# A change to a kernel

A Trainium2 kernel in raw Bass. Each change is traced through the code before it is run; then its result is given, and at the end why.

## The inputs

From the reference program:

~~~python
kernel_name = 'mk_recurrent_d4_jaxref_r8_c0a422'
~~~

The reference program's inputs, by name, type and shape:

~~~text
L0_attn_hidden_states: float32 [2, 1024, 128]
L0_attn_w_q: float32 [32, 128]
L0_attn_w_k: float32 [32, 128]
L0_attn_w_v: float32 [32, 128]
L0_attn_w_o: float32 [128, 32]
L0_attn_gate: float32 [1]
L0_attn_memory: float32 [32, 32]
L0_attn_memory_norm: float32 [32]
L0_ffn_cond: float32 [4, 512, 64]
L0_ffn_mask: float32 [4, 512]
L0_ffn_W_shared: float32 [128, 128]
L0_ffn_W_expert: float32 [128, 128]
L0_ffn_W_gate: float32 [128, 7]
L0_ffn_bias: float32 [128]
L1_attn_W_in: float32 [128, 512]
L1_attn_b_in: float32 [512]
L1_attn_W_xp: float32 [256, 64]
L1_attn_b_xp: float32 [64]
L1_attn_W_dt: float32 [256, 128]
L1_attn_b_dt: float32 [128]
L1_attn_W_out: float32 [256, 128]
L1_attn_b_out: float32 [128]
L1_attn_A_log: float32 [64]
L1_attn_D: float32 [128]
L1_ffn_norm_weight: float32 [128]
L1_ffn_router_w: float32 [8, 128]
L1_ffn_sw1: float32 [128, 512]
L1_ffn_sb1: float32 [512]
L1_ffn_sw2: float32 [512, 128]
L1_ffn_sb2: float32 [128]
L1_ffn_ew1: float32 [8, 128, 512]
L1_ffn_eb1: float32 [8, 512]
L1_ffn_ew2: float32 [8, 512, 128]
L1_ffn_eb2: float32 [8, 128]
L2_attn_w_G: float32 [8, 4, 128]
L2_attn_b_G: float32 [8, 4]
L2_attn_w_K: float32 [8, 64, 128]
L2_attn_w_V: float32 [8, 64, 128]
L2_attn_w_Q: float32 [8, 64, 128]
L2_attn_w_O: float32 [512, 128]
L2_attn_init_K_rec: float32 [4, 32, 64]
L2_attn_init_V_rec: float32 [4, 32, 64]
L2_ffn_W_r: float32 [128, 128]
L2_ffn_W_k: float32 [128, 128]
L2_ffn_W_v: float32 [128, 128]
L2_ffn_mu_r: float32 [128]
L2_ffn_mu_k: float32 [128]
L3_attn_w_qkv: float32 [192, 128]
L3_attn_w_out: float32 [128, 64]
L3_attn_b_out: float32 [128]
L3_ffn_router_w: float32 [16, 128]
L3_ffn_router_bias: float32 [16]
L3_ffn_up_proj: float32 [16, 128, 64]
L3_ffn_gate_proj: float32 [16, 128, 64]
L3_ffn_down_proj: float32 [16, 64, 128]
L3_ffn_sh_gate: float32 [128, 128]
L3_ffn_sh_up: float32 [128, 128]
L3_ffn_sh_down: float32 [128, 128]
~~~

## The kernel

This version passes the check below. Parts that the changes do not touch are left out, as marked.

~~~python
from contextlib import ExitStack
import numpy as np
import concourse.bass as bass
from concourse import mybir
ALU = mybir.AluOpType
ACT = mybir.ActivationFunctionType
AX = mybir.AxisListType
F32 = mybir.dt.float32
BF16 = mybir.dt.bfloat16
U32 = mybir.dt.uint32
B, T, D = 2, 1024, 128
P = 128
GT = 512
G = T // GT
CT = 128
C = GT // CT
DM = 32
EPS_MEM = 1e-6
EPS = 1e-5
EPS_RMS = 1e-8
NGATE = 7
KVG = 2 * DM + NGATE
ST = 64
E1, H1 = 8, 512
SB = 4
NBLK = 2 * T // P + E1 - 1
NSB = -(-NBLK // SB)
# ... lines 28 to 32 left out
HJ = H1 // P
NH, NE, L, DK = 8, 4, 32, 64
# ... lines 35 to 57 left out
EXP_TANH = "exp_and_others"
# ... lines 59 to 61 left out
PACK0 = [("wqk", 2 * DM), ("wkvg", KVG), ("wsh", D), ("wex", D), ("bias", 1), ("mnorm", DM),
         ("gate", 1)]
SMALL0 = [("mem", DM + 1), ("wo", D)]
PACK1 = [("win", 512), ("wdt", 2 * D), ("wxp", 2 * ST), ("wout", 2 * D), ("rw", E1), ("sw1", H1), ("sw2", HJ * D)]
BIAS1 = [("bin", 4), ("bdt", 1), ("bout", 1), ("dskip", 1), ("wn", 1), ("sb1", HJ), ("sb2", 1), ("eb1", E1 * HJ)]
SMALL1 = [("alog", 1), ("bxp", 1)]
# ... lines 68 to 90 left out
def columns(pack):
    at, out = 0, {}
    for name, n in pack:
        out[name] = (at, at + n)
        at += n
    return out, at
class Steps:
    def __init__(self, sem, batch, reached):
        self.sem, self.batch, self.count, self.reached = sem, batch, 0, reached
    def step(self, *milestone, by=1):
        self.count += by
        if milestone:
            self.reached[(self.batch,) + milestone] = (self.sem.name, self.count)
        return self.sem, by
class Names:
    def __init__(self, table, now):
        self.table, self.now = table, now
# ... lines 108 to 111 left out
def four_layers(nc, known, x_in, cf, cb, p0, s0, p1, b1, s1, eb2, ew1, ew2, p2, bg, p3, wout3, out):
    everything = {}
    with ExitStack() as ctx:
        def sb(name, shape, dt=F32):
            return ctx.enter_context(nc.sbuf_tensor(name, shape, dt))
        sems = {}
        def sem(name):
            sems[name] = ctx.enter_context(nc.semaphore(name))
            return sems[name]
        def at_of(b, *milestone):
            name, value = known[(b,) + milestone] if known else ("stores", 16)
            return sems[name], value
        def packed(tile, pack):
# ... lines 125 to 132 stand in the diff
        w1s = sb("w1s", [P, 2])
        w_ew2 = sb("w_ew2", [P, E1 * H1])
        seeded = w_ew2[:, 0:C * NE * 4 * (L + 1)].rearrange("p (c e b t) -> p c e b t", c=C, e=NE, b=4)
        g2s = sb("g2s", [P, C * 16])
# ... lines 137 to 144 left out
        w2t = sb("w2", [P, columns(PACK2)[1]])
        w_bg = sb("w_bg", [P, 32])
        sum3 = sb("sum3", [P, 3, C * NE], BF16)
        sum_r = sb("sum_r", [P, C * NE])
# ... lines 149 to 156 stand in the diff
        constb = sb("constb", [P, columns(CONSTB)[1]], BF16)
        K, KB = packed(const, CONST), packed(constb, CONSTB)
        ident = K["ident"]
# ... lines 160 to 163 left out
        causal = K["causal"]
# ... lines 165 to 171 left out
        flag = sb("flag", [P, 4])
        half0 = sb("half0", [P, 1])
        half1 = sb("half1", [P, 8])
        neg_a = sb("neg_a", [P, 2])
        xs = sb("x", [P, B, T])
        xn_a = sb("xn_a", [P, T + 1])
        xn_b = sb("xn_b", [P, T])
        xn = [None, xn_b[:, :], xn_a[:, 1:T + 1], xn_b[:, :]]
        xn0 = [xn_a[:, 1:T + 1], xn_b[:, :]]
# ... lines 181 to 183 left out
        tz = sb("tz", [P, GT])
        room = sb("arena", [P, ROOM])
        used, ends = [0], []
        def take(shape, parts=P, dt=F32):
            n = int(np.prod(shape))
            words = n if dt == F32 or dt == U32 else (n + 1) // 2
            v = room[0:parts, used[0]:used[0] + words]
            used[0] += words
            ends.append(used[0])
            if dt != F32:
                v = v.bitcast(dt)
            names = "abcdef"[:len(shape)]
            if len(shape) == 1:
                return v
            return v.rearrange(f"p ({' '.join(names)}) -> p {' '.join(names)}", **dict(zip(names, shape)))
# ... lines 199 to 222 left out
        before = take([E1, 2 * C + 1])
# ... lines 224 to 232 left out
        bias = take([B, NBLK, HJ])
# ... lines 234 to 238 left out
        decay = take([T // 2])
# ... lines 240 to 243 left out
        ssum = take([2, GT])
# ... lines 245 to 272 stand in the diff
        prob = take([3, 4, L * NE])
# ... lines 274 to 324 left out
        banks = ctx.enter_context(nc.psum_tensor("bank", [P, 8, GT], F32))
        bank = [banks[:, i] for i in range(8)]
        ready = {n: sem(f"loaded_{n}") for n in ("norms", "input_0", "input_1", "input_2", "input_3", "first", "one", "experts", "blank", "two", "three")}
# ... lines 328 to 335 left out
        once_v, once_a = Steps(sem("once_vector"), 0, everything), Steps(sem("once_scalar"), 0, everything)
# ... lines 337 to 339 left out
        def gs(g):
            return slice(g * GT, (g + 1) * GT)
        def cs(c):
            return slice(c * CT, (c + 1) * CT)
        def hs(g):
            return slice(g * GT // 2, (g + 1) * GT // 2)
        def half_of(h):
            return slice(h * ST, (h + 1) * ST)
        def streams(makers, now):
            live = {}
            def advance(name):
# ... lines 351 to 354 left out
                next(live[name], None)
                now[:] = kept
            return advance
        with nc.Block() as block:
# ... lines 359 to 378 stand in the diff
                ov = out.rearrange("b p t -> (b p) t")
                for name, pieces in (
                        ("norms", ((const[:, 0:2 * P], cf[:, 0:2 * P]),)),
                        ("input_0", ((xs[:, 0, 0:GT], xv[0:P, 0:GT]),)),
# ... lines 383 to 389 stand in the diff
                    for dst, src in pieces:
                        sp.dma_start(dst, src).then_inc(ready[name], 16)
                sp.wait_ge(*at_of(0, "blank"))
                for n in range(B):
                    sp.dma_start(slots_in[n].rearrange("(b p) d -> p b d", p=P),
                                 work[:, 0:NBLK * P].rearrange("p (b d) -> p b d", d=P)).then_inc(ready["blank"], 16)
# ... lines 396 to 453 left out
            def _(pe):
# ... lines 455 to 457 left out
                def at(*m):
                    return at_of(now[1], *m)
                def step(*m):
                    growing.discard((now[1],) + m)
                    return prog["tensor", now[0], now[1]].step(*m)
                def fresh(ring, *job):
                    while True:
                        i = rings[ring][turn[ring] % 4]
                        turn[ring] += 1
                        if owner.get(i) not in growing:
                            break
                    emptied(i)
                    owner[i] = (now[1],) + job
                    if job[0] in ("ff", "s", "o3", "eo") or job[0:2] == ("xc", 1):
                        growing.add(owner[i])
                    reached[job + ("bank",)] = i
                    return bank[i]
# ... lines 475 to 486 left out
                def mm(o, lhsT, rhs, start=True, stop=True):
                    return nc.tensor.matmul(o, lhsT, rhs, start=start, stop=stop, skip_group_check=True)
# ... lines 489 to 491 left out
                def norm(l, g):
                    if l:
                        pe.wait_ge(*at("x", l, g))
                    mm(fresh("slow", "xc", l, g)[:], center[:], xs[:, now[1], gs(g)]).then_inc(*step("xc", l, g))
                def variance(l, g):
                    pe.wait_ge(*at("sq", l, g))
# ... lines 498 to 559 stand in the diff
                    yield
# ... lines 561 to 564 left out
                    if not now[1]:
                        pe.wait_ge(ready["two"], 32)
# ... lines 567 to 915 left out
                def layer3(g):
# ... lines 917 to 963 left out
                    for i in range(len(units) + 2):
# ... lines 965 to 968 left out
                        if i == 2:
                            ob = fresh("slow", "o3", g)
                            ff = fresh("slow", "ff", 3, g)
# ... lines 972 to 1004 left out
                pe.wait_ge(ready["norms"], 16)
                for n in range(B):
                    now[1] = n
                    for g in range(G):
                        pe.wait_ge(ready[f"input_{n * G + g}"], 16)
                        norm(0, g)
                for n in range(B):
# ... lines 1012 to 1021 stand in the diff
                    advance(name)
# ... lines 1023 to 1036 left out
            def _(act):
                now = [0, 0]
                reached = Names(everything, now)
                def at(*m):
                    return at_of(now[1], *m)
                def held(*job):
                    return known.get((now[1],) + job + ("bank",), 0)
                def psum(*job):
                    return bank[held(*job)]
                def step(*m):
                    return prog["scalar", now[0], now[1]].step(*m)
                def after(*needs):
                    s = s_now()
                    if not s.count and now[0]:
                        s = prog["scalar", now[0] - 1, now[1]]
                    if s.count:
                        act.wait_ge(s.sem, s.count)
                    for m in needs:
                        act.wait_ge(*at(*m))
                def fn(o, i, f, bias=0.0, scale=1.0, **kw):
                    return nc.scalar.activation(o, i, f, bias=bias, scale=scale, **kw)
# ... lines 1058 to 1087 left out
                def norm0():
# ... lines 1089 to 1097 left out
                    def powers0(n, g):
                        now[1] = n
                        act.wait_ge(*at("var", 0, g, "read"))
                        fn(rs0[n][:, g], rs0[n][:, g], ACT.Exp, scale=-0.5).then_inc(*step("rs", 0, g))
# ... lines 1102 to 1105 left out
                    powers0(0, 1)
                    logs0(1, 1)
# ... lines 1108 to 1144 stand in the diff
                    nc.scalar.preload_act_table_set(LN_EXP)
                    yield
                    for g in range(G):
                        act.wait_ge(*at("var", 1, g))
                        fn(sq[:, g], psum("var", 1, g)[:], ACT.Ln, bias=EPS * EPS_RMS, scale=1 + EPS_RMS).then_inc(
# ... lines 1150 to 1162 left out
                    fn(pr[:], psum("rt1")[:, 0:2 * C * E1].rearrange("p (c k) -> p c k", k=E1), ACT.Exp,
                       scale=-1.0).then_inc(*step("rt1", "read"))
# ... lines 1165 to 1366 left out
                    def gated():
                        after(("r2", g))
                        fn(tr[:], psum("r2", g)[:], ACT.Tanh, scale=0.5).then_inc(*step("r2", g, "read"))
                        after(("k2", g))
                        fn(kr[:], psum("k2", g)[:], ACT.Relu).then_inc(*step("k2", g, "read"))
                        after()
                        fn(kr[:], kr[:], ACT.Square).then_inc(*step("kr", g))
# ... lines 1374 to 1455 left out
                def layer3(g):
# ... lines 1457 to 1482 left out
                    for i in range(len(units) + 2):
# ... lines 1484 to 1507 left out
                        if i >= 7 and g == 0:
                            next(ahead, None)
                        if i == len(units):
                            after(("ob3", g))
                            fn(o3[:, g], psum("ob3", g)[0:DK], ACT.Copy).then_inc(*step("o3_s", g))
# ... lines 1513 to 1519 stand in the diff
                now[:] = [4, 0]
# ... lines 1521 to 1533 left out
            def _(dve):
# ... lines 1535 to 1537 left out
                def at(*m):
                    return at_of(now[1], *m)
                def held(*job):
                    return known.get((now[1],) + job + ("bank",), 0)
                def psum(*job):
                    return bank[held(*job)]
                def step(*m):
                    return prog["vector", now[0], now[1]].step(*m)
                def after(*needs):
                    s = prog["vector", now[0], now[1]]
                    if not s.count and now[0]:
                        s = prog["vector", now[0] - 1, now[1]]
                    if s.count:
                        dve.wait_ge(s.sem, s.count)
                    for m in needs:
                        dve.wait_ge(*at(*m))
# ... lines 1554 to 1558 left out
                def add_up(l, g):
                    after()
                    xg = xs[:, now[1], gs(g)]
# ... lines 1562 to 1568 left out
                def merge(l, g, half_s, bias):
                    after(("ff", l, g), ("tz", l, g))
                    v.scalar_tensor_tensor(hz[:], psum("ff", l, g)[:], bias, half_s, ALU.add, ALU.mult).then_inc(
                        *step("ff", l, g, "read"))
                    after()
                    v.scalar_tensor_tensor(hz[:], tz[:], 1.0, hz[:], ALU.add, ALU.mult).then_inc(*step())
# ... lines 1575 to 1582 stand in the diff
                        for g in range(G):
                            dve.wait_ge(*at("rs", 0, g))
                            v.tensor_tensor(xn0[n][:, gs(g)], psum("xc", 0, g)[:], rs0[n][:, g], ALU.mult).then_inc(
                                *step("xn", 0, g))
# ... lines 1587 to 1598 stand in the diff
                    v.tensor_scalar(half1[:, 6:7], W1["bdt"], -1.0, None, ALU.mult).then_inc(*k.step())
                    v.tensor_reduce(flag[:, 2:3], W0["mnorm"], AX.X, ALU.add).then_inc(*k.step())
                    done()
                    v.tensor_scalar(flag[:, 2:3], flag[:, 2:3], EPS_MEM, None, ALU.is_ge).then_inc(*k.step())
                    dve.wait_ge(*at_of(0, "gate exp"))
                    v.tensor_scalar(flag[:, 3:4], flag[:, 3:4], 1.0, None, ALU.add).then_inc(*k.step())
                    done()
# ... lines 1606 to 1699 stand in the diff
                        v.max(tops[:, c], scores[:, c]).then_inc(*step())
# ... lines 1701 to 1704 left out
                    cc = slice(g * C, (g + 1) * C)
                    v.tensor_copy(idf[:, cc], idx[:, cc]).then_inc(*step())
                def combination(g, idf, w1, w2, oh, cm, n, *name):
                    cc = slice(g * C, (g + 1) * C)
# ... lines 1709 to 1818 left out
                    v.tensor_reduce(bias[:, n], bias_f[:], AX.X, ALU.add).then_inc(*step("bias"))
# ... lines 1820 to 2119 left out
                def layer3(g):
# ... lines 2121 to 2165 left out
                    for i in range(len(units) + 2):
# ... lines 2167 to 2180 left out
                        for _ in range(ROUTE3_STEPS[g].get(i, 0)):
                            next(routing[0], None)
                    after(("s", 3, g))
                    v.tensor_scalar(s3h[:], psum("s", 3, g)[:], W3["bout"], 0.5, ALU.add, ALU.mult).then_inc(
# ... lines 2185 to 2191 stand in the diff
                now[:] = [4, 0]
                expert_blocks()
# ... lines 2194 to 2205 left out
            def _(pool):
                now = [1, 0]
                def at(*m):
                    return at_of(now[1], *m)
# ... lines 2210 to 2216 stand in the diff
                    n = now[1]
                    for _ in range(7):
                        yield
                    pool.wait_ge(ready["blank"], 16 * B)
# ... lines 2221 to 2255 left out
                def store_rows(q):
                    n, count = q // NSB, len(blocks_of(q))
# ... lines 2258 to 2335 left out
    def rows(w, p=P):
        return w.reshape(-1, p, w.shape[-1]).transpose(1, 0, 2).reshape(p, -1)
# ... lines 2338 to 2344 left out
    p0 = pack([np.concatenate([a["L0_attn_w_q"], a["L0_attn_w_k"]]).T,
               np.concatenate([a["L0_attn_w_k"], a["L0_attn_w_v"], a["L0_ffn_W_gate"].T]).T,
               a["L0_ffn_W_shared"].T, a["L0_ffn_W_expert"].T, col(a["L0_ffn_bias"]),
               np.repeat(mn[None], P, 0), np.repeat(a["L0_attn_gate"][None], P, 0)], PACK0)
    s0 = pack([np.concatenate([a["L0_attn_memory"], mn[:, None]], 1), a["L0_attn_w_o"].T], SMALL0)
    p1 = pack([a["L1_attn_W_in"], rows(a["L1_attn_W_dt"]), rows(a["L1_attn_W_xp"]), rows(a["L1_attn_W_out"]),
               a["L1_ffn_router_w"].T, a["L1_ffn_sw1"], rows(a["L1_ffn_sw2"])], PACK1)
    b1 = pack([col(a["L1_attn_b_in"]),
               col(a["L1_attn_b_dt"]), col(a["L1_attn_b_out"]), col(a["L1_attn_D"]), col(a["L1_ffn_norm_weight"]),
               col(a["L1_ffn_sb1"]), col(a["L1_ffn_sb2"]), col(a["L1_ffn_eb1"])], BIAS1)
    s1 = pack([col(a["L1_attn_A_log"], ST), col(a["L1_attn_b_xp"], ST)], SMALL1)
# ... lines 2356 to 2373 left out
    cf, cb = constants()
# ... lines 2375 to 2381 left out
    _, known = build({})
# ... lines 2383 to 2385 left out
~~~

## The check

Each version is built for the chip and then run in the instruction-level simulator with its race detector on. The run must end, and the outputs must be finite and agree with the reference within bounds. A version can fail by a data race, a semaphore race, a deadlock, NaN or inf, wrong values, a read of memory that it has not written, or a refusal by the build. The simulator fills memory that was never written with NaN and refuses most reads of bytes that still belong to an earlier tile.

## Change 1, to the kernel above

~~~diff
--- before.py
+++ after.py
@@ -125,8 +125,7 @@
             where, _ = columns(pack)
             return {name: tile[:, a:b] for name, (a, b) in where.items()}
         w0t = sb("w0", [P, columns(PACK0)[1]])
-        w0s_all = sb("w0s", [P, columns(SMALL0)[1]])
-        w0s = w0s_all[0:DM]
+        w0s = sb("w0s", [P, columns(SMALL0)[1]])
         w1t = sb("w1", [P, columns(PACK1)[1]])
         vd = w1t[:, 0:NB * DK].rearrange("p (n d) -> p n d", d=DK)
         w1b = sb("w1b", [P, columns(BIAS1)[1]])
@@ -149,8 +148,7 @@
         sum_t = sb("sum_t", [3 * C * NE, P], BF16)
         w3t = sb("w3", [P, columns(PACK3)[1]])
         w_out3 = sb("w_out3", [DK, D])
-        W0, S0, S1 = packed(w0t, PACK0), packed(w0s, SMALL0), packed(w1s, SMALL1)
-        S0_all = packed(w0s_all, SMALL0)
+        W0, W0S, S1 = packed(w0t, PACK0), packed(w0s, SMALL0), packed(w1s, SMALL1)
         W1 = packed(w1t, PACK1) | packed(w1b, BIAS1)
         W2, W3 = packed(w2t, PACK2), packed(w3t, PACK3)
         const = sb("const", [P, columns(CONST)[1]])
@@ -245,28 +243,24 @@
         hid = take([HJ, GT])
         used[0] = 0
         NG = B * G
-        ek = take([NG, GT], ST)
-        sgq_all = take([NG, GT])
-        sgq = sgq_all[0:DM]
-        sgk_all = take([NG, GT])
-        sgk = sgk_all[0:DM]
+        ek = take([2, GT])
+        sgq = take([GT])
+        sgk = take([GT])
         et = take([NG, C, DM])
         ktok = take([NG, C, DM])
         vtok0 = take([NG, C, 2 * DM])
         logit = take([NG * C, 8])
         att = take([NG, C, P])
-        state_all = take([B, 2 * C + 1, 2, DM + 1])
-        state = state_all[0:DM]
+        state = take([C, 2, DM + 1])
         den = take([NG, C, 2])
         parts = take([NG, C, 2, DM])
         ctok = take([NG, C, DM])
-        comb0_all = take([NG, GT])
-        comb0 = comb0_all[0:DM]
+        comb0 = take([GT])
         tz0 = take([NG, GT])
         gz0 = take([NG, GT])
         top = take([NG * C, 8])
         gw = take([NG * C, 6])
-        ysc = take([NG, C, P])
+        xw = take([NG, GT])
         sq0 = [sq, take([2, GT])]
         rs0 = [rs, take([2, GT])]
         used[0] = KEPT
@@ -359,20 +353,6 @@
             rings = {"quick": [0, 1, 2, 3], "slow": [4, 5, 6, 7]}
             turn = {"quick": 0, "slow": 0}
             owner = {}
-            def staggered(layer, now, together=None):
-                left = [(n, g, layer(g)) for n in range(B) for g in range(G)]
-                while left and together != 0:
-                    for job in list(left):
-                        now[1] = job[0]
-                        if next(job[2], "end") == "end":
-                            left.remove(job)
-                    together = together and together - 1
-                for n in range(B):
-                    now[1] = n
-                    mine = [job[2] for job in left if job[0] == n]
-                    while mine:
-                        mine = [job for job in mine if next(job, "end") != "end"]
-                now[1] = 0
             @block.sync
             def _(sp):
                 xv = x_in.rearrange("b p t -> (b p) t")
@@ -383,7 +363,8 @@
                         ("input_1", ((xs[:, 0, GT:T], xv[0:P, GT:T]),)),
                         ("input_2", ((xs[:, 1, 0:GT], xv[P:2 * P, 0:GT]),)),
                         ("input_3", ((xs[:, 1, GT:T], xv[P:2 * P, GT:T]),)),
-                        ("first", ((const[:, 2 * P:], cf[:, 2 * P:]), (w0t[:], p0), (w0s, s0), (w1b[:], b1), (w1s[half_of(0)], s1), (w1s[half_of(1)], s1),
+                        ("first", ((const[:, 2 * P:], cf[:, 2 * P:]), (w0t[:], p0),
+                                   *((w0s[n * DM:(n + 1) * DM], s0) for n in range(NG)), (w1b[:], b1), (w1s[half_of(0)], s1), (w1s[half_of(1)], s1),
                                    (w_bg[:], bg.rearrange("k a -> a k").to_broadcast([P, 32])))),
                         ("one", ((w1t[:], p1),)),
                         ("experts", ((w_ew2[:].rearrange("p (e j d) -> p e j d", e=E1, j=HJ), ew2),))):
@@ -498,62 +479,98 @@
                     growing.discard((now[1], "xc", l, g))
                     mm(fresh("quick", "var", l, g)[:], mean[:],
                        (sq if l else sq0[now[1]])[:, g]).then_inc(*step("var", l, g))
-                def layer0(g):
-                    n, j = now[1] * G + g, now[1]
-                    xg = xn0[j][:, gs(g)]
-                    pe.wait_ge(*at("xn", 0, g))
-                    o = fresh("quick", "qk0", g)
-                    mm(o[0:2 * DM], W0["wqk"], xg).then_inc(*step("qk0", g))
-                    yield
-                    o = fresh("quick", "kvg0", g)
+                def layer0():
+                    def x0(n):
+                        return xn0[n // G][:, gs(n % G)]
+                    def rows(n):
+                        return slice(n * DM, (n + 1) * DM)
+                    def tokens(n):
+                        pe.wait_ge(*at_of(n // G, "xn", 0, n % G))
+                        o = fresh("quick", "kvg0", n)
+                        for c in range(C):
+                            i = mm(o[:, c * KVG:(c + 1) * KVG], x0(n)[:, cs(c)], W0["wkvg"])
+                        i.then_inc(*step("kvg0", n))
+                    def features(name, columns):
+                        o = fresh("quick", name)
+                        for n in range(NG):
+                            pe.wait_ge(*at_of(n // G, "xn", 0, n % G))
+                            i = mm(o[rows(n)], W0["wqk"][:, columns], x0(n))
+                        i.then_inc(*step(name))
+                    def dense(n):
+                        ff[n] = fresh("slow", "ff", 0, n)
+                        mm(ff[n][:], W0["wsh"], x0(n), stop=False)
+                    ff = [None] * NG
+                    tokens(0)
+                    tokens(1)
+                    features("k0", slice(DM, 2 * DM))
+                    features("q0", slice(0, DM))
+                    tokens(2)
+                    tokens(3)
+                    dense(0)
+                    dense(1)
+                    o = [fresh("quick", "a0", n) for n in range(NG)]
+                    pe.wait_ge(*at("sgk"))
+                    pe.wait_ge(*at("sgq"))
                     for c in range(C):
-                        i = mm(o[:, c * KVG:(c + 1) * KVG], xg[:, cs(c)], W0["wkvg"])
-                    i.then_inc(*step("kvg0", g))
-                    o = fresh("slow", "y0", g)
+                        for n in range(NG):
+                            i = mm(o[n][:, cs(c)], sgk[rows(n), cs(c)], sgq[rows(n), cs(c)])
+                            if c == C - 1:
+                                i.then_inc(*step("a0", n))
+                    dense(2)
+                    dense(3)
+                    o = fresh("quick", "kv0")
+                    for n in range(NG):
+                        pe.wait_ge(*at("vtok0", n))
+                        pe.wait_ge(*at("ktok0", n))
                     for c in range(C):
-                        i = mm(o[:, cs(c)], xg[:, cs(c)], W0["wex"])
-                    i.then_inc(*step("y0", g))
-                    yield
-                    o = fresh("quick", "kv0", g)
-                    pe.wait_ge(*at("vtok0", g))
-                    pe.wait_ge(*at("ktok0", g))
+                        for b in range(B):
+                            first, second = b * G, b * G + 1
+                            mm(o[rows(second), 0:DM + 1], ktok[:, first, c], vtok0[:, first, c, 0:DM + 1], start=c == 0, stop=False)
+                            if c < C - 1:
+                                local = slice((c + 1) * 64, (c + 1) * 64 + DM + 1)
+                                mm(o[rows(first), local], ktok[:, first, c], vtok0[:, first, c, 0:DM + 1], start=c == 0, stop=False)
+                    for c in range(C - 1):
+                        local = slice((c + 1) * 64, (c + 1) * 64 + DM + 1)
+                        for b in range(B):
+                            second = b * G + 1
+                            i = mm(o[rows(second), local], ktok[:, second, c], vtok0[:, second, c, 0:DM + 1], start=False)
+                    i.then_inc(*step("kv0"))
+                    pe.wait_ge(*at("gates0"))
+                    for n in range(NG):
+                        o = fresh("quick", "w0", n)
+                        for c in range(C):
+                            i = nc.tensor.transpose(o[:, cs(c)], gw[:, n * C + c, 5:6].to_broadcast([P, P]), ident[:])
+                        i.then_inc(*step("w0", n))
+                    for n in range(NG):
+                        pe.wait_ge(*at("xw", n))
+                        mm(ff[n][:], W0["wex"], xw[:, n], start=False).then_inc(*step("ff", 0, n))
+                    o = [fresh("quick", "num0", n) for n in range(NG)]
+                    pe.wait_ge(*at("state"))
                     for c in range(C):
-                        i = mm(o[0:DM, c * 64:c * 64 + 64], ktok[:, n, c], vtok0[:, n, c])
-                    i.then_inc(*step("kv0", g))
-                    yield
-                    o = fresh("quick", "a0", g)
-                    pe.wait_ge(*at("sgk", g))
-                    for c in range(C):
-                        i = mm(o[:, cs(c)], sgk_all[:, n, cs(c)], sgq_all[:, n, cs(c)])
-                    i.then_inc(*step("a0", g))
-                    yield
-                    pe.wait_ge(*at("ysc", g))
-                    ff = fresh("slow", "ff", 0, g)
-                    mm(ff[:], W0["wsh"], xg, stop=False)
-                    for c in range(C):
-                        i = mm(ff[:, cs(c)], ysc[:, n, c], ident[:], start=False, stop=c == C - 1)
-                    i.then_inc(*step("ff", 0, g))
-                    o = fresh("quick", "num0", g)
-                    pe.wait_ge(*at("att0", g))
-                    pe.wait_ge(*at("state", g))
-                    for c in range(C):
-                        local = 2 * c * (DM + 1)
-                        mm(o[:, local:local + 2 * (DM + 1)], sgq_all[:, n, cs(c)],
-                           state_all[:, j, g * C + c].rearrange("p k d -> p (k d)"), start=c == 0, stop=False)
-                    for c in range(C):
-                        local = 2 * c * (DM + 1)
-                        i = mm(o[:, local:local + DM + 1], att[:, n, c], vtok0[:, n, c, 0:DM + 1], start=False)
-                    i.then_inc(*step("num0", g))
-                    yield
-                    o = fresh("quick", "ct0", g)
-                    pe.wait_ge(*at("ctok", g))
-                    for c in range(C):
-                        i = nc.tensor.transpose(o[0:DM, cs(c)], ctok[:, n, c], ident[:])
-                    i.then_inc(*step("ct0", g))
-                    yield
-                    o = fresh("slow", "s", 0, g)
-                    pe.wait_ge(*at("comb0", g))
-                    mm(o[:], S0_all["wo"], comb0_all[:, n]).then_inc(*step("s", 0, g))
+                        local = slice(2 * c * (DM + 1), 2 * (c + 1) * (DM + 1))
+                        for n in range(NG):
+                            mm(o[n][:, local], sgq[rows(n), cs(c)], state[rows(n), c].rearrange("p k d -> p (k d)"),
+                               start=c == 0, stop=False)
+                    for n in range(NG):
+                        pe.wait_ge(*at("att0", n))
+                        for c in range(C):
+                            local = 2 * c * (DM + 1)
+                            i = mm(o[n][:, local:local + DM + 1], att[:, n, c], vtok0[:, n, c, 0:DM + 1], start=False)
+                        i.then_inc(*step("num0", n))
+                    for b in range(B):
+                        o = fresh("quick", "ct0", b)
+                        for n in (b * G, b * G + 1):
+                            pe.wait_ge(*at("ctok", n))
+                        for c in range(C):
+                            for n in (b * G, b * G + 1):
+                                i = mm(o[rows(n), cs(c)], ctok[:, n, c], ident[:])
+                        i.then_inc(*step("ct0", b))
+                    for b in range(B):
+                        o = [fresh("slow", "s", 0, b * G + g) for g in range(G)]
+                        pe.wait_ge(*at("comb0", b))
+                        for g in range(G):
+                            n = b * G + g
+                            mm(o[g][:], W0S["wo"][rows(n)], comb0[rows(n)]).then_inc(*step("s", 0, n))
                 def front():
                     for g in range(G):
                         norm(1, g)
@@ -1012,10 +1029,10 @@
                     now[1] = n
                     for g in range(G):
                         variance(0, g)
-                pe.wait_ge(ready["first"], 16 * 7)
+                pe.wait_ge(ready["first"], 16 * 10)
                 now[1] = 0
                 mm(fresh("quick", "mb")[:, 0:2], mean[:], w1b[:, 4:6]).then_inc(*step("mb"))
-                staggered(layer0, now)
+                layer0()
                 pe.wait_ge(ready["one"], 16)
                 now[:] = [1, 0]
                 for name in FIRST:
@@ -1108,37 +1125,42 @@
                     powers0(1, 0)
                     powers0(1, 1)
                     now[1] = 0
-                    act.wait_ge(ready["first"], 16 * 7)
+                    act.wait_ge(ready["first"], 16 * 10)
                     fn(flag[:, 3:4], W0["gate"], ACT.Exp, scale=-1.0).then_inc(*once_a.step("gate exp"))
                     fn(neg_a[:, 0:1], S1["alog"], ACT.Exp).then_inc(*once_a.step("a exp"))
-                def layer0(g):
-                    n = now[1] * G + g
-                    after(("qk0", g))
-                    qk = psum("qk0", g)[0:2 * DM]
-                    fn(ek[:, n], qk, ACT.Relu, scale=-1.0).then_inc(*step())
-                    after()
-                    fn(ek[:, n], ek[:, n], ACT.Exp, scale=-1.0).then_inc(*step("ek", g))
-                    yield
-                    act.wait_ge(*at_of(0, "consts"))
-                    after(("kvg0", g))
-                    kv = psum("kvg0", g)[:, 0:C * KVG].rearrange("p (c k) -> p c k", k=KVG)
-                    fn(vtok0[:, n, :, 0:DM], kv[:, :, DM:2 * DM], ACT.Copy).then_inc(*step("vtok0", g))
-                    fn(et[:, n], kv[:, :, 0:DM], ACT.Relu, scale=-1.0).then_inc(*step())
-                    after()
-                    fn(et[:, n], et[:, n], ACT.Exp, scale=-1.0).then_inc(*step("et", g))
-                    yield
-                    after(("gdiff", g))
-                    fn(gw[:, n * C:(n + 1) * C, 1], gw[:, n * C:(n + 1) * C, 0], ACT.Exp).then_inc(
-                        *step("gexp", g))
-                    yield
-                    after(("ff", 0, g))
-                    fn(tz0[:, n], psum("ff", 0, g)[:], ACT.Tanh, scale=0.5, bias=half0[:]).then_inc(*step("tz", 0, g))
-                    fn(gz0[:, n], psum("ff", 0, g)[:], ACT.Identity, scale=0.5, bias=half0[:]).then_inc(
-                        *step("ff", 0, g, "read"))
-                    yield
-                    after(("ct0", g))
-                    fn(comb0[:, n], psum("ct0", g)[0:DM], ACT.Copy).then_inc(*step("comb0", g))
-                    reached[("ct0", g, "read")] = reached[("comb0", g)]
+                def layer0():
+                    def tokens(n):
+                        act.wait_ge(*at("kvg0", n))
+                        kv = psum("kvg0", n)[:, 0:C * KVG].rearrange("p (c k) -> p c k", k=KVG)
+                        fn(vtok0[:, n, :, 0:DM], kv[:, :, DM:2 * DM], ACT.Copy).then_inc(*step("vtok0", n))
+                        fn(et[:, n], kv[:, :, 0:DM], ACT.Relu, scale=-1.0).then_inc(*step())
+                        after()
+                        fn(et[:, n], et[:, n], ACT.Exp, scale=-1.0).then_inc(*step("et", n))
+                    def features(name, k):
+                        act.wait_ge(*at(name))
+                        fn(ek[:, k], psum(name)[:], ACT.Relu, scale=-1.0).then_inc(*step())
+                        after()
+                        fn(ek[:, k], ek[:, k], ACT.Exp, scale=-1.0).then_inc(*step("e" + name))
+                    tokens(0)
+                    tokens(1)
+                    features("k0", 0)
+                    features("q0", 1)
+                    tokens(2)
+                    tokens(3)
+                    act.wait_ge(*at("gdiff"))
+                    fn(gw[:, :, 1], gw[:, :, 0], ACT.Exp).then_inc(*step("gexp"))
+                    nc.scalar.preload_act_table_set(EXP_TANH)
+                    act.wait_ge(*at("consts"))
+                    for n in range(NG):
+                        act.wait_ge(*at("ff", 0, n))
+                        fn(tz0[:, n], psum("ff", 0, n)[:], ACT.Tanh, scale=0.5, bias=half0[:]).then_inc(*step("tz", 0, n))
+                        fn(gz0[:, n], psum("ff", 0, n)[:], ACT.Identity, scale=0.5, bias=half0[:]).then_inc(
+                            *step("ff", 0, n, "read"))
+                    for b in range(B):
+                        half = slice(b * G * DM, (b + 1) * G * DM)
+                        act.wait_ge(*at("ct0", b))
+                        fn(comb0[half], psum("ct0", b)[half], ACT.Copy).then_inc(*step("comb0", b))
+                        reached[("ct0", b, "read")] = reached[("comb0", b)]
                 def front():
                     for g in range(G):
                         square(1, g)
@@ -1513,7 +1535,7 @@
                             reached[("ob3", g, "read")] = reached[("o3_s", g)]
                     gate(3, g, psum("ff", 3, g)[:], 0.0, ("ff", 3, g))
                 norm0()
-                staggered(layer0, now)
+                layer0()
                 now[:] = [1, 0]
                 for name in FIRST:
                     advance(name)
@@ -1575,8 +1597,6 @@
                     add_up(l, g)
                 def norm0():
                     v.memset(tz[:, 0:GT // 2], 0.0).then_inc(*once_v.step("zeros"))
-                    for unused in (w0s_all[DM:2 * DM], w0s_all[2 * DM:P], sgq_all[:], sgk_all[:], comb0_all[:]):
-                        v.memset(unused, 0.0).then_inc(*once_v.step("padded"))
                     dve.wait_ge(*at_of(0, "memsets"))
                     for n in range(B):
                         now[1] = n
@@ -1587,12 +1607,20 @@
                             reached[("xc", 0, g, "read")] = reached[("xn", 0, g)]
                     now[1] = 0
                     k = once_v
-                    dve.wait_ge(ready["first"], 16 * 7)
+                    dve.wait_ge(ready["first"], 16 * 10)
+                    dve.wait_ge(*at_of(0, "a exp"))
+                    v.tensor_scalar(neg_a[:, 0:1], neg_a[:, 0:1], -1.0, None, ALU.mult).then_inc(*k.step())
+                    dve.wait_ge(k.sem, k.count)
+                    dve.wait_ge(*at_of(0, "mb"))
+                    v.tensor_tensor(neg_a[:, 1:2], neg_a[:, 0:1], bank[known.get((0, "mb", "bank"), 0)][:, 0:1],
+                                    ALU.mult).then_inc(*k.step("decay scale"))
+                    everything[(0, "mb", "read")] = everything[(0, "decay scale")]
+                def constants0():
+                    k = once_v
                     def done():
                         dve.wait_ge(k.sem, k.count)
-                    for n in range(B):
-                        v.tensor_copy(state[:, n, :, 1], S0["mem"].rearrange("p (a d) -> p a d", a=1).to_broadcast(
-                            [DM, 2 * C + 1, DM + 1])).then_inc(*k.step())
+                    v.tensor_copy(state[:, :, 1], W0S["mem"].rearrange("p (a d) -> p a d", a=1).to_broadcast(
+                        [P, C, DM + 1])).then_inc(*k.step())
                     v.tensor_scalar(half0[:], W0["bias"], 0.5, None, ALU.mult).then_inc(*k.step())
                     v.tensor_scalar(half1[:, 0:4], W1["bin"], 0.5, None, ALU.mult).then_inc(*k.step())
                     v.tensor_scalar(half1[:, 4:6], w1b[:, 5:7], 0.5, None, ALU.mult).then_inc(*k.step())
@@ -1606,94 +1634,98 @@
                     v.reciprocal(flag[:, 3:4], flag[:, 3:4]).then_inc(*k.step())
                     done()
                     v.tensor_tensor(flag[:, 1:2], flag[:, 3:4], flag[:, 2:3], ALU.mult).then_inc(*k.step())
-                    v.tensor_scalar(flag[:, 0:1], flag[:, 3:4], -1.0, 1.0, ALU.mult, ALU.add).then_inc(*k.step())
-                    dve.wait_ge(*at_of(0, "a exp"))
-                    v.tensor_scalar(neg_a[:, 0:1], neg_a[:, 0:1], -1.0, None, ALU.mult).then_inc(*k.step())
-                    done()
-                    dve.wait_ge(*at_of(0, "mb"))
-                    v.tensor_tensor(neg_a[:, 1:2], neg_a[:, 0:1], bank[known.get((0, "mb", "bank"), 0)][:, 0:1],
-                                    ALU.mult).then_inc(*k.step("consts"))
-                    everything[(0, "mb", "read")] = everything[(0, "consts")]
+                    v.tensor_scalar(flag[:, 0:1], flag[:, 3:4], -1.0, 1.0, ALU.mult, ALU.add).then_inc(*k.step("consts"))
                     done()
                 def gate_weights():
+                    dve.wait_ge(*at("gexp"))
+                    v.tensor_scalar(gw[:, :, 2], gw[:, :, 1], 1.0, None, ALU.add).then_inc(*step())
+                    after()
+                    v.reciprocal(gw[:, :, 3], gw[:, :, 2]).then_inc(*step())
+                    after()
+                    v.tensor_tensor(gw[:, :, 4], gw[:, :, 1], gw[:, :, 3], ALU.mult).then_inc(*step())
+                    after()
+                    v.tensor_tensor(gw[:, :, 5], gw[:, :, 4], gw[:, :, 3], ALU.add).then_inc(*step("gates0"))
+                def layer0():
+                    def tokens(n):
+                        cc = slice(n * C, (n + 1) * C)
+                        kv = psum("kvg0", n)[:, 0:C * KVG].rearrange("p (c k) -> p c k", k=KVG)
+                        dve.wait_ge(*at("et", n))
+                        v.tensor_copy(logit[:, cc, 0:NGATE], kv[:, :, 2 * DM:KVG]).then_inc(*step())
+                        v.scalar_tensor_tensor(ktok[:, n], kv[:, :, 0:DM], 0.0, et[:, n], ALU.max,
+                                               ALU.add).then_inc(*step("ktok0", n))
+                        reached[("kvg0", n, "read")] = reached[("ktok0", n)]
+                        after()
+                        for c in range(n * C, (n + 1) * C):
+                            v.max(top[:, c], logit[:, c]).then_inc(*step())
+                    def features(name, out, k):
+                        dve.wait_ge(*at("e" + name))
+                        v.scalar_tensor_tensor(out[:], psum(name)[:], 0.0, ek[:, k], ALU.max, ALU.add).then_inc(
+                            *step("sg" + name[0]))
+                        reached[(name, "read")] = reached[("sg" + name[0],)]
+                    def combined(n):
+                        dve.wait_ge(*at("num0", n))
+                        r = psum("num0", n)[:, 0:2 * C * (DM + 1)].rearrange("p (c k d) -> p c k d", c=C, k=2)
+                        v.tensor_scalar(den[:, n], r[:, :, :, DM], EPS_MEM, None, ALU.max).then_inc(*step())
+                        after()
+                        v.reciprocal(den[:, n], den[:, n]).then_inc(*step())
+                        after()
+                        v.tensor_tensor(den[:, n], den[:, n], flag[:, 0:2].rearrange(
+                            "p (a k) -> p a k", a=1).to_broadcast([P, C, 2]), ALU.mult).then_inc(*step())
+                        after()
+                        v.tensor_tensor(parts[:, n], r[:, :, :, 0:DM], den[:, n].rearrange(
+                            "p c (k a) -> p c k a", a=1).to_broadcast([P, C, 2, DM]), ALU.mult).then_inc(
+                            *step("num0", n, "read"))
+                        after()
+                        v.tensor_tensor(ctok[:, n], parts[:, n, :, 0], parts[:, n, :, 1], ALU.add).then_inc(
+                            *step("ctok", n))
+                    def gated(n):
+                        dve.wait_ge(*at("ff", 0, n, "read"))
+                        v.scalar_tensor_tensor(gz0[:, n], tz0[:, n], 1.0, gz0[:, n], ALU.add, ALU.mult).then_inc(
+                            *step("gz0", n))
+                    tokens(0)
+                    tokens(1)
+                    features("k0", sgk, 0)
+                    features("q0", sgq, 1)
+                    tokens(2)
+                    tokens(3)
+                    after()
+                    v.tensor_tensor(gw[:, :, 0], top[:, :, 1], top[:, :, 0], ALU.subtract).then_inc(*step("gdiff"))
+                    constants0()
+                    gate_weights()
+                    for n in range(NG):
+                        dve.wait_ge(*at("a0", n))
+                        v.tensor_tensor(att[:, n], psum("a0", n)[:].rearrange("p (c k) -> p c k", k=P),
+                                        causal[:].rearrange("p (a k) -> p a k", a=1).to_broadcast([P, C, P]),
+                                        ALU.mult).then_inc(*step("att0", n))
+                        reached[("a0", n, "read")] = reached[("att0", n)]
+                    dve.wait_ge(*at("kv0"))
+                    for b in range(B):
+                        second = slice((b * G + 1) * DM, (b * G + 2) * DM)
+                        v.tensor_copy(state[second, 0, 0], psum("kv0")[second, 0:DM + 1]).then_inc(*step())
+                    for c in range(1, C):
+                        after()
+                        v.tensor_tensor(state[:, c, 0], state[:, c - 1, 0], psum("kv0")[:, c * 64:c * 64 + DM + 1],
+                                        ALU.add).then_inc(*step("state"))
+                    reached[("kv0", "read")] = reached[("state",)]
+                    for n in range(NG):
+                        dve.wait_ge(*at("w0", n))
+                        v.tensor_tensor(xw[:, n], xn0[n // G][:, gs(n % G)], psum("w0", n)[:], ALU.mult).then_inc(*step("xw", n))
+                        reached[("w0", n, "read")] = reached[("xw", n)]
+                    for b in range(B):
+                        for n in (b * G, b * G + 1):
+                            gated(n)
+                        for n in (b * G, b * G + 1):
+                            combined(n)
                     for b in range(B):
                         for g in range(G):
-                            dve.wait_ge(*at_of(b, "gexp", g))
-                    v.tensor_scalar(gw[:, :, 2], gw[:, :, 1], 1.0, None, ALU.add).then_inc(*step())
-                    after()
-                    v.reciprocal(gw[:, :, 3], gw[:, :, 2]).then_inc(*step())
-                    after()
-                    v.tensor_tensor(gw[:, :, 4], gw[:, :, 1], gw[:, :, 3], ALU.mult).then_inc(*step())
-                    after()
-                    v.tensor_tensor(gw[:, :, 5], gw[:, :, 4], gw[:, :, 3], ALU.add).then_inc(*step("gates0"))
-                def layer0(g):
-                    n, j = now[1] * G + g, now[1]
-                    cc = slice(n * C, (n + 1) * C)
-                    qk = psum("qk0", g)
-                    kv = psum("kvg0", g)[:, 0:C * KVG].rearrange("p (c k) -> p c k", k=KVG)
-                    after(("ek", g))
-                    v.scalar_tensor_tensor(sgq[:, n], qk[0:DM], 0.0, ek[0:DM, n], ALU.max,
-                                           ALU.add).then_inc(*step())
-                    v.scalar_tensor_tensor(sgk[:, n], qk[DM:2 * DM], 0.0, ek[DM:2 * DM, n], ALU.max,
-                                           ALU.add).then_inc(*step("sgk", g))
-                    reached[("qk0", g, "read")] = reached[("sgk", g)]
-                    yield
-                    after(("kvg0", g), ("et", g))
-                    v.tensor_copy(logit[:, cc, 0:NGATE], kv[:, :, 2 * DM:KVG]).then_inc(*step())
-                    v.scalar_tensor_tensor(ktok[:, n], kv[:, :, 0:DM], 0.0, et[:, n], ALU.max,
-                                           ALU.add).then_inc(*step("ktok0", g))
-                    reached[("kvg0", g, "read")] = reached[("ktok0", g)]
-                    after()
-                    for c in range(n * C, (n + 1) * C):
-                        v.max(top[:, c], logit[:, c]).then_inc(*step())
-                    after()
-                    v.tensor_tensor(gw[:, cc, 0], top[:, cc, 1], top[:, cc, 0], ALU.subtract).then_inc(
-                        *step("gdiff", g))
-                    yield
-                    for c in range(C):
-                        k = g * C + c
-                        after(("kv0", g), *([("state", g - 1)] if g and not c else []))
-                        v.tensor_tensor(state[:, j, k + 1, 0], state[:, j, k, 0],
-                                        psum("kv0", g)[0:DM, c * 64:c * 64 + DM + 1], ALU.add).then_inc(*step("state", g))
-                    reached[("kv0", g, "read")] = reached[("state", g)]
-                    yield
-                    if not n:
-                        gate_weights()
-                    dve.wait_ge(*at_of(0, "gates0"))
-                    after(("y0", g))
-                    v.tensor_tensor(ysc[:, n], psum("y0", g)[:].rearrange("p (c k) -> p c k", k=P),
-                                    gw[:, cc, 5:6].to_broadcast([P, C, P]), ALU.mult).then_inc(*step("ysc", g))
-                    reached[("y0", g, "read")] = reached[("ysc", g)]
-                    after(("a0", g))
-                    v.tensor_tensor(att[:, n], psum("a0", g)[:].rearrange("p (c k) -> p c k", k=P),
-                                    causal[:].rearrange("p (a k) -> p a k", a=1).to_broadcast([P, C, P]),
-                                    ALU.mult).then_inc(*step("att0", g))
-                    reached[("a0", g, "read")] = reached[("att0", g)]
-                    yield
-                    after(("num0", g))
-                    r = psum("num0", g)[:, 0:2 * C * (DM + 1)].rearrange("p (c k d) -> p c k d", c=C, k=2)
-                    v.tensor_scalar(den[:, n], r[:, :, :, DM], EPS_MEM, None, ALU.max).then_inc(*step())
-                    after()
-                    v.reciprocal(den[:, n], den[:, n]).then_inc(*step())
-                    after()
-                    v.tensor_tensor(den[:, n], den[:, n], flag[:, 0:2].rearrange(
-                        "p (a k) -> p a k", a=1).to_broadcast([P, C, 2]), ALU.mult).then_inc(*step())
-                    after()
-                    v.tensor_tensor(parts[:, n], r[:, :, :, 0:DM], den[:, n].rearrange(
-                        "p c (k a) -> p c k a", a=1).to_broadcast([P, C, 2, DM]), ALU.mult).then_inc(
-                        *step("num0", g, "read"))
-                    after()
-                    v.tensor_tensor(ctok[:, n], parts[:, n, :, 0], parts[:, n, :, 1], ALU.add).then_inc(
-                        *step("ctok", g))
-                    yield
-                    after(("ff", 0, g, "read"))
-                    v.scalar_tensor_tensor(gz0[:, n], tz0[:, n], 1.0, gz0[:, n], ALU.add, ALU.mult).then_inc(
-                        *step())
-                    yield
-                    after(("s", 0, g))
-                    v.tensor_tensor(gz0[:, n], psum("s", 0, g)[:], gz0[:, n], ALU.mult).then_inc(*step("s", 0, g, "read"))
-                    after()
-                    v.tensor_tensor(xs[:, j, gs(g)], xs[:, j, gs(g)], gz0[:, n], ALU.add).then_inc(*step("x", 1, g))
+                            n = b * G + g
+                            now[1] = 0
+                            after(("s", 0, n))
+                            v.tensor_tensor(gz0[:, n], psum("s", 0, n)[:], gz0[:, n], ALU.mult).then_inc(*step("s", 0, n, "read"))
+                            after()
+                            now[1] = b
+                            v.tensor_tensor(xs[:, b, gs(g)], xs[:, b, gs(g)], gz0[:, n], ALU.add).then_inc(*step("x", 1, g))
+                    now[1] = 0
                 def top2(g, scores, tops, idx, idf, n):
                     after()
                     for c in range(g * C, (g + 1) * C):
@@ -2185,7 +2217,7 @@
                         *step("s", 3, g, "read"))
                     merge(3, g, s3h[:], 0.0)
                 norm0()
-                staggered(layer0, now, 5)
+                layer0()
                 now[:] = [1, 0]
                 for name in FIRST:
                     advance(name)
@@ -2210,7 +2242,7 @@
                 def step(*m):
                     return prog["gpsimd", now[0], now[1]].step(*m)
                 for tile, value, name in ((xn_a[:, 0:1], 0.0, "edge"), (vtok0[:], 1.0, "ones"),
-                                          (logit[:], -3e38, "logits"), (state_all[:], 0.0, "memsets"),
+                                          (logit[:], -3e38, "logits"), (state[:], 0.0, "memsets"),
                                           (work[:, 0:NBLK * P], 0.0, "blank")):
                     nc.gpsimd.memset(tile, value).then_inc(*once.step(name))
                 def front():
~~~

### Trace

1. Hunks in order.
- `w0s` becomes a full [128, 161] tile, viewed as `W0S`.
- Arena: `ek` [128,2,512]; `sgq`, `sgk`, `comb0` [128,512]; `state` [128,4,2,33]; `ysc` replaced by `xw` [128,4,512].
- `staggered` removed.
- "first" loads `s0` four times, at partitions 0, 32, 64, 96.
- PE `layer0` rewritten on partition tiles `rows(n)`; waits on "first" go from `16 * 7` to `16 * 10`.
- ACT `layer0` rewritten, with a table preload.
- DVE: padding memsets removed, `constants0` split off and moved, `layer0` rewritten.
- Pool: the memset "memsets" now covers `state[:]`.

2. "first" count: const, w0t, four `w0s`, w1b, two `w1s`, w_bg give 10 DMAs, so 160. All three engines wait for 160, the full total. The arena shrinks in every changed take (`xw` equals `ysc` at 2048 words), so space needs no sum.

3. Who writes the unpadded tiles? `features` writes `out[:]` over 128 partitions, from banks whose four `o[rows(n)]` quadrants are each written with `start=True`. `comb0[half]` covers 0:64 and 64:128. `w0s` is filled by four DMAs. `state[:, :, 1]` comes from `constants0`, and `state[:, 0, 0]` from the Pool memset plus the copies to partitions 32:64 and 96:128. The removed memsets carried no wait; `dve.wait_ge(*at_of(0, "memsets"))` stays and covers "ones" and "logits" on the same counter.

4. PE operands. a0: `sgk[rows(n)]` and `sgq[rows(n)]` start at the same partition 32n, with output on 128 partitions. The Trainium skill, "TensorE: Matmul & The Clock Gate", allows tile positions at 0/32/64/96 matching the operand starts. The Trainium skill, "PSUM — Partial Sum Buffer", warns that different row tiles must not write one bank at once, while column tiles may. a0, num0 and s each take one bank per n. k0, q0, kv0 and ct0 differ only in output partitions, which are column tiles. Within `num0`, bank n gets a 32-row matmul from `sgq[rows(n)]` and later a 128-row matmul from `att`, with no wait between that covers the first matmul. These overlap in rows; MATMULs start and end in program order by the TensorE page. This stays a small open risk.

5. Quick ring, turn counted from the first `tokens(0)` as t: kvg0 0,1 (t, t+1), k0, q0 (t+2, t+3), kvg0 2,3 (t+4, t+5), a0 0..3 (t+6..t+9), kv0 (t+10), w0 0..3 (t+11..t+14), num0 0..3 (t+15..t+18), ct0 0,1 (t+19, t+20). The body of `emptied` is left out; by the `"read"` names it waits for the previous owner's read.
- a0 0..3 need the reads of k0, q0, kvg0 2, kvg0 3. DVE order is tokens 0,1, k0, q0, tokens 2,3, fed by ACT in that order, needing nothing later from PE.
- kv0 takes the bank of a0 0 and needs `att0` 0. DVE gets there after `gdiff`, `constants0` and `gate_weights` (needs "gexp", which ACT issues after "gdiff").
- w0 0..2 need att0 1..3; w0 3 needs ("kv0","read") = `state`, which DVE issues before `xw` 0.
- num0 0..3 need xw 3, 0, 1, 2, already waited.
- ct0 0 takes the bank of num0 0, ct0 1 that of num0 1; `combined` reads them.
- Slow: ff 0..3 hold all four banks until stepped; s 0..3 then need ("ff",0,n,"read") from ACT, which precedes its `ct0` waits. No cycle appears.

6. kv0 written-bits, b=0. At c=0: `o[32:64, 0:33]` with start, `o[0:32, 64:97]` with start, different quadrants. At c=1: quadrant 1 accumulates in columns 0:33; quadrant 0 writes 128:161 without start, bits clear, so it overwrites. c=2 writes 192:225; c=3 only accumulates. The second loop writes quadrant 1 at 64, 128, 192 with clear bits. DVE reads columns 64:97, 128:161, 192:225 on 128 partitions and 0:33 on `second` only: all written. Values: `state[first,c]` is the sum of chunks below c; `state[second,0]` is the whole first group, as the old `k = g * C + c` chain gave.

7. num0 and ff: `start=c == 0` clears bank n once, columns 0:66 up to 198:264 are then overwritten, and `att` terms add on 0:33 of each. ff: `wsh` with start, then `wex` over `xw = xn0 * gw5` broadcast per token; lhsT `W0["wex"]` gives features on partitions, the same sum as the old transposed `ysc`. The w0 transpose takes a zero-step fp32 input into fp32 PSUM; the Trainium skill does not say whether a zero-step operand is refused.

8. ACT against DVE on one bank. kvg0: DVE waits "et", after both ACT reads. k0/q0: DVE waits "ek0"/"eq0", after the Relu. ct0 and ff are read by ACT alone. ACT overwrites `vtok0` and `et`: the old `act.wait_ge(*at_of(0, "consts"))` is gone from before the `vtok0` write. The Pool memset of `vtok0` is still ordered: Pool "memsets" → DVE wait → "xn" → PE wait in `tokens` → "kvg0" → ACT wait. The same chain closes it.

9. Same-engine neighbours on DVE. The state chain: the two copies, then `after()` before each add; `state[:, :, 1]` is finished by `done()` in `constants0` long before "state". `gate_weights` has `after()` between steps; its first op waits "gexp". `gated(n)` waits ("ff",0,n,"read"), counted after "tz" on the same semaphore. `combined` begins with writes to `den[:, n]`, disjoint from neighbours; `flag[:, 0:2]` is closed by the final `done()`. `v.max` reads `logit` behind `after()`; `gdiff` likewise. Two-SBUF-input ops all start at partition 0.

10. Tail loop and semaphores. n=0: `after(("s",0,0))` on the batch 0 semaphore, multiply, `after()`, add with `step("x",1,0)`. n=2: `now[1] = 0`, multiply, `after()`, `now[1] = 1`, add stepping the batch 1 semaphore to 1. n=3 touches `gz0[:, 3]` and `xs[:, 1, 512:1024]`, disjoint from that add. Batch 1's scalar and tensor layer-0 semaphores now count only norm steps. Could batch 1's layer 1 then start on ACT without waiting for `comb0`? Its `square(1, g)` depends on PE `norm`, which waits ("x",1,g), which follows "s", which follows "comb0"; the chain holds.

11. "consts" now precedes the use of `half0` on ACT (`act.wait_ge(*at("consts"))`). `neg_a` ends at "decay scale", earlier on `once_v` than "consts", so later waits on "consts" still cover it. "mb","read" is set. PE reads of `gw[:, :, 5]` wait "gates0"; `xw` and `att0` are waited per n; a0 waits both "sgk" and "sgq".

12. No fault follows from the printed lines. The remaining risks are a build refusal of the zero-step transpose input or the partition-96 tiles, and the mixed row tiles in num0. The riskiest new access is the shared kv0 bank, closed by `start=c == 0` on one matmul per quadrant and `dve.wait_ge(*at("kv0"))`. The forecast is a pass.

Verdict before the run: it passes the check (chance of passing: 66 in 100).

### Result

The version passed the check.

## Why change 1 passed

A near version failed with a data race:

~~~text
PsumBankConflict: PSUM bank conflict (core 0): DVE READ(bank) and the earlier Activation READ(bank) both use PSUM bank 1, partitions 0-31, and nothing orders them: the earlier instruction is Activation instruction #16 and engine DVE is only synchronized with Activation instructions through #14.
Prior Instruction I-6526 : ACT Activation out=[dt.float32@arena_set+2048:[[25952, 128], [1, 128]]] in=[dt.float32@bank_set+512:[[4096, 128], [71, 4], [1, 32]], 0, -1, 0] func=ActivationFunctionType.Relu  update:S[l0_b0_scalar]++1
[cut]
~~~

From that version to this one:

~~~diff
--- before.py
+++ after.py
@@ -1650,10 +1650,10 @@
                         cc = slice(n * C, (n + 1) * C)
                         kv = psum("kvg0", n)[:, 0:C * KVG].rearrange("p (c k) -> p c k", k=KVG)
-                        dve.wait_ge(*at("kvg0", n))
+                        dve.wait_ge(*at("et", n))
                         v.tensor_copy(logit[:, cc, 0:NGATE], kv[:, :, 2 * DM:KVG]).then_inc(*step())
-                        after(("et", n))
                         v.scalar_tensor_tensor(ktok[:, n], kv[:, :, 0:DM], 0.0, et[:, n], ALU.max,
                                                ALU.add).then_inc(*step("ktok0", n))
                         reached[("kvg0", n, "read")] = reached[("ktok0", n)]
+                        after()
                         for c in range(n * C, (n + 1) * C):
                             v.max(top[:, c], logit[:, c]).then_inc(*step())
~~~

The fragile place is the `kvg0` bank, read by two engines. ACT's `tokens` reads it twice, with the Copy into `vtok0` and the Relu into `et`. DVE's `tokens` reads it for `logit` and `ktok`. The rule comes from the Trainium skill, "PSUM — Partial Sum Buffer": two engines must not access one bank and quadrant at once, reads against reads and disjoint columns included. The message applies the same rule.

The near version opened DVE's `tokens` with `dve.wait_ge(*at("kvg0", n))`, a wait on PE alone, and reached `after(("et", n))` only after the `logit` copy. Its message names an ACT Relu reading bank 1 with `[71, 4], [1, 32]`, which is `kv[:, :, 0:DM]` with `KVG` = 71. The output `arena_set+2048` is `et[:, 0]`, after 1024 + 512 + 512 words of `ek`, `sgq` and `sgk`. The DVE read is the `logit` copy, since the `ktok` read stands behind `after(("et", n))`.

This version waits `dve.wait_ge(*at("et", n))` first. "et" is stepped by the Exp, which follows ACT's `after()` over both PSUM reads. The old kernel had the same guard in `after(("kvg0", g), ("et", g))`. The added `after()` before `v.max` keeps the `logit` write ahead of its read, which `after(("et", n))` did in the near version.

The trace in hindsight. The forecast was right. Step 8 decided it: "DVE waits "et", after both ACT reads". Step 12 named kv0 as riskiest; the near version broke on kvg0.

Step 5, "need xw 3, 0, 1, 2", is false: turns t+15..t+18 reuse t+11..t+14, so xw 0, 1, 2, 3. Step 10, "semaphore to 1", is false: `norm0` already stepped it twice with "xn", so 3.

Steps 5 and 10 rested on left-out lines: `emptied`, `square`. The build accepted the zero-step transpose input and the partition-96 tiles, and the simulator raised nothing on `num0`'s mixed row tiles; on a chip these are not run.

To carry over. When a rewrite moves the waits of ScalarE and VectorE code that reads one PSUM bank, check that the second engine's first read waits on a step made by the first engine's last read or by a later compute instruction of that engine. A wait on the matmul alone leaves the two readers unordered, even on disjoint columns.
